# A change to a kernel

A Trainium2 kernel in raw Bass. Each change is traced through the code before it is run; then its result is given, and at the end why.

## The inputs

From the reference program:

~~~python
kernel_name = 'mk_vit_tower_postln_d2_tok_img256_r4_d77a67'
~~~

The reference program's inputs, by name, type and shape:

~~~text
x: float32 [8, 1, 1024, 64]
L0_tok_d_gamma_batched: float32 [1024, 1024]
L0_tok_Wq: float32 [64, 64]
L0_tok_bq: float32 [64]
L0_tok_Wk: float32 [64, 64]
L0_tok_bk: float32 [64]
L0_tok_Wv: float32 [64, 64]
L0_tok_bv: float32 [64]
L0_tok_Wo: float32 [64, 64]
L0_tok_bo: float32 [64]
L0_tok_prelu_a: float32 []
L0_attn_in_proj_w: float32 [256, 64]
L0_attn_conv_w: float32 [128, 1, 4]
L0_attn_conv_b: float32 [128]
L0_attn_sel_w: float32 [48, 128]
L0_attn_dt_w: float32 [128, 16]
L0_attn_dt_b: float32 [128]
L0_attn_A: float32 [128, 16]
L0_attn_D_param: float32 [128]
L0_attn_out_w: float32 [64, 128]
L0_ffn_gate_w: float32 [64, 16]
L0_ffn_gate_b: float32 [16]
L0_ffn_w1: float32 [16, 64, 128]
L0_ffn_w2: float32 [16, 64, 128]
L0_ffn_w3: float32 [16, 128, 64]
L1_attn_w_qkv: float32 [192, 64]
L1_attn_w_proj: float32 [64, 64]
L1_attn_b_proj: float32 [64]
L1_attn_rel_bias: float32 [127]
L1_ffn_route_id: int32 [64]
L1_ffn_Wi: float32 [128, 64]
L1_ffn_bi: float32 [128]
L1_ffn_Wr: float32 [2, 16, 128, 128]
L1_ffn_br: float32 [2, 16, 128]
L1_ffn_Ws: float32 [2, 1, 128, 128]
L1_ffn_bs: float32 [2, 1, 128]
L1_ffn_Wo: float32 [64, 128]
L1_ffn_bo: float32 [64]
~~~

## The kernel

This version passes the check below. Parts that the changes do not touch are left out, as marked.

~~~python
from contextlib import ExitStack
import numpy as np
import concourse.bass as bass
from concourse import mybir
F32 = mybir.dt.float32
BF16 = mybir.dt.bfloat16
I32 = mybir.dt.int32
ALU = mybir.AluOpType
ACT = mybir.ActivationFunctionType
AX = mybir.AxisListType
P = 128
B, T, D = 8, 1024, 64
PAIRS = B // 2
NT = T // P
CH = 512
NC = T // CH
E = 128
NS = 16
NX = 16
HID = 128
WS, H, HD = 64, 8, 8
NW = T // WS
LAYERS = 2
EPS = 1e-5
WCOL = HID + 1
PER = dict(
    x_loaded=16, w_routed=16 * LAYERS * 2 * NT, stored=16,
    q_ps=NC, k_ps=NC, vw_ps=2, qk_sb=2 * NC, vw_sb=2, scores=2 * NT, masked=2 * NT, retained=2 * NT,
    y_ready=2, yT_ps=2, h0_ready=2,
    xin_ps=2, xin_sb=2, z_ps=2, z_ready=2, conv_ready=2, xc_ready=2, sel_ps=2, dt_ps=2, sel_hi=2, sel_split=2,
# ... lines 31 to 37 stand in the diff
    proj_ps=NW // 2,
    f_in_ps=2, f0_ready=2, l0_ps=2, l1_ps=2, l0_first=1, l0_second=1, l1_first=1, l1_second=1, f_out_ps=1,
    r_ready=8, centred=8, squared=8, var_ps=8, ln_log=8, rstd=8, h_ready=8,
)
def build_tower(nc, i, out):
    with ExitStack() as ctx:
        def sb(name, shape, dt=F32):
            return ctx.enter_context(nc.sbuf_tensor(name, shape, dt))
        sem = {n: ctx.enter_context(nc.semaphore(n)) for n in PER}
        loaded = ctx.enter_context(nc.semaphore("loaded"))
# ... lines 48 to 53 stand in the diff
        dve_chain = ctx.enter_context(nc.semaphore("dve_chain"))
        act_chain = ctx.enter_context(nc.semaphore("act_chain"))
        pair_done = ctx.enter_context(nc.semaphore("pair_done"))
        decayT = sb("decayT", [P, NT, T])
        wq_bd = sb("wq_bd", [P, P])
        wk_bd = sb("wk_bd", [P, P])
        wvo_bd = sb("wvo_bd", [P, P])
        wvT = sb("wvT", [D, D])
        wo_tok = sb("wo_tok", [D, D])
        vec = sb("vec", [P, i["vec"].shape[1]])
        rows = sb("rows", [P, i["rows"].shape[1]])
        in_proj = sb("in_proj", [P, 2 * E])
        selT = sb("selT", [P, P])
        sel_dt = sb("sel_dt", [NS, E])
        dt_wT = sb("dt_wT", [NS, E])
# ... lines 69 to 76 stand in the diff
        av_bd = sb("av_bd", [P, P])
# ... lines 78 to 87 stand in the diff
        average = consts[:, 2 * P:3 * P]
        head_mask = consts[:, 3 * P:3 * P + H]
        order = consts[:, 3 * P + H:3 * P + H + NX]
        VEC = {n: k for k, n in enumerate(i["vec_names"])}
        def v(name, k=0):
            return vec[:, VEC[name] + k:VEC[name] + k + 1]
        vo_row = sb("vo_row", [P, P])
# ... lines 95 to 127 stand in the diff
        g1 = sb("g1", [P, NT * 2])
        g2 = sb("g2", [P, NT * 2])
        acc = y_tok
        vb = sb("vb", [P, NW, H // 2, 2, 2, HD + 1])
        qb = scratch[:, 8:10].rearrange("p a (w q) -> p (a w) q", q=P)
        rmax = sb("rmax", [P, 2, H])
        rsum = sb("rsum", [P, 2, H])
        ps = ctx.enter_context(nc.psum_tensor("ps", [P, 8, CH], F32))
        def banks(k, n=2):
            return ps[:, k:k + n, :].rearrange("p a b -> p (a b)")
# ... lines 138 to 140 left out
        def att_shift(w):
            return rs[:, (w % 2) * CH:(w % 2 + 1) * CH]
        def att_prob(w):
            return xc[:, 0, (w % 2) * CH:(w % 2 + 1) * CH]
        def att_probT(w):
            return zs[:, 0, (w % 2) * CH:(w % 2 + 1) * CH]
        def att_out(m):
            return xc[:, 1, (m % 2) * P:(m % 2 + 1) * P]
# ... lines 149 to 154 stand in the diff
            return scratch[:, 2 * l + g]
        def at(pair, name, n):
            return pair * PER[name] + n
        def link(e, chain, per_pair, pair, count, ins):
            count[0] += 1
            ins.then_inc(chain, 1)
# ... lines 161 to 192 stand in the diff
                for g in range(2):
                    for j in range(NT):
                        expert = sp.value_load(route[:, bass.ds(pair * (2 * NT) + (g * NT + j), 1)],
                                               min_val=0, max_val=NX - 1)
                        for l in range(LAYERS):
                            sp.dma_start(w_ring[:, l, g, j, :], table_dram[:, l, bass.ds(expert, 1), :])\
                              .then_inc(sem["w_routed"], 16)
                sp.wait_ge(sem["h_ready"], at(pair, "h_ready", 8))
                sp.dma_start(out[:, bass.ts(pair, T)], h[4][:, :]).then_inc(sem["stored"], 16)
# ... lines 202 to 236 stand in the diff
                    pool.wait_ge(sem["gated"], at(pair, "gated", k + 1))
                    if k >= 8:
                        pool.wait_ge(sem["summed"], at(pair, "summed", k - 7))
                    a = acc[:, 4 * c:4 * c + 4, g, :]
                    pool.tensor_tensor(a, a, gated_out(k), ALU.add).then_inc(sem["summed"], 1)
                for w in range(NW):
# ... lines 243 to 245 left out
                    pool.tensor_tensor(
                        att_shift(w).rearrange("p (a b) -> p a b", a=H),
                        att_bias(w).rearrange("p (a b) -> p a b", a=H),
                        rmax[:, w % 2, :].unsqueeze(2).to_broadcast([P, H, WS]),
# ... lines 250 to 256 stand in the diff
            pe.matmul(ps[:, 2, 0:E], sel_dt[:, :], dt_wT[:, :], start=True, stop=True).then_inc(fold_ps, 1)
            pe.wait_ge(fold_sb, 1)
            with pe.Fori(0, PAIRS) as pair:
                mm = pe.matmul
                def norm(k):
                    for c in range(NC):
                        cols = slice(c * CH, (c + 1) * CH)
                        pe.wait_ge(sem["r_ready"], at(pair, "r_ready", 2 * k + 2))
                        mm(ps[:, 4 + c, :], centre, res[:, cols], start=True, stop=True).then_inc(sem["centred"], 1)
                    for c in range(NC):
                        cols = slice(c * CH, (c + 1) * CH)
                        pe.wait_ge(sem["squared"], at(pair, "squared", 2 * k + c + 1))
                        mm(ps[:, 6 + c, :], average, sq[:, cols], start=True, stop=True).then_inc(sem["var_ps"], 1)
# ... lines 270 to 282 left out
                def scores(k):
                    g, s = divmod(k, NT)
                    half = slice(D * g, D * g + D)
                    pe.wait_ge(sem["qk_sb"], at(pair, "qk_sb", 2 * NC))
# ... lines 287 to 293 left out
                for k in range(2 * NT):
# ... lines 295 to 299 left out
                    for t in range(NT):
                        m = mm(ps[:, 4 + g, t * D:(t + 1) * D], scratch[:, k % 4, t * P:(t + 1) * P],
# ... lines 302 to 313 stand in the diff
                    if g:
                        pe.wait_ge(sem["xin_sb"], at(pair, "xin_sb", 1))
                    for c in range(NC):
                        m = mm(ps[:, c, :], in_proj[half, 0:E], h[0][half, c * CH:(c + 1) * CH], start=True, stop=True)
# ... lines 318 to 320 left out
                    for c in range(NC):
# ... lines 322 to 324 left out
                for g in range(2):
# ... lines 326 to 333 left out
                    for c in range(NC):
                        m = mm(ps[:, 6 + c, :], w_dt[:, :], xc[:, g, c * CH:(c + 1) * CH], start=True, stop=True)
                    m.then_inc(sem["dt_ps"], 1)
                def spread(k):
                    g, n = divmod(k, NS)
                    pe.wait_ge(sem["sel_split"], at(pair, "sel_split", 2))
                    pe.wait_ge(sem["z_ready"], at(pair, "z_ready", 2))
# ... lines 341 to 376 stand in the diff
                    m = mm(ps[:, 6, t * 2 * NX:(t + 1) * 2 * NX], h[1][:, t * P:(t + 1) * P], gate_bd[:, :],
                           start=True, stop=True)
                m.then_inc(sem["logit_ps"], 1)
# ... lines 380 to 392 stand in the diff
                    if k + 1 < 4 * NX:
                        hidden(k + 1)
                    pe.wait_ge(sem["hidden"], at(pair, "hidden", k + 1))
                    if k >= 2:
                        pe.wait_ge(sem["gated"], at(pair, "gated", k - 1))
                    for t in range(4):
                        m = mm(ps[:, 4 + k % 2, t * D:(t + 1) * D],
                               scratch[:, 3 + k % 3, t * P:(t + 1) * P], w3[:, e, :], start=True, stop=True)
                    m.then_inc(sem["expert_ps"], 1)
                pe.wait_ge(sem["summed"], at(pair, "summed", 4 * (NX - 1)))
# ... lines 403 to 407 left out
                pe.wait_ge(sem["h_ready"], at(pair, "h_ready", 4))
# ... lines 409 to 421 left out
                def att_scores(w):
                    pe.wait_ge(sem["q_blocks"], at(pair, "q_blocks", 2 * NC))
# ... lines 424 to 448 left out
                def att_out_turn(m_):
                    pe.wait_ge(sem["normed"], at(pair, "normed", 2 * m_ + 2))
                    pe.transpose(ps[:, 4 + m_ % 2, 3 * P:4 * P], att_out(m_), ident).then_inc(sem["outT_ps"], 1)
# ... lines 452 to 471 left out
                pe.wait_ge(sem["h_ready"], at(pair, "h_ready", 6))
                for g in range(2):
                    half = slice(D * g, D * g + D)
# ... lines 475 to 490 left out
                for g in range(2):
                    pe.wait_ge(sem["l1_first"], at(pair, "l1_first", 1))
                    pe.wait_ge(sem["l1_second"], at(pair, "l1_second", 1))
                    for c in range(NC):
                        m = mm(ps[D * g:D * g + D, c, :], foT[:, :], ffn_in(2, g)[:, c * CH:(c + 1) * CH],
                               start=True, stop=True)
                m.then_inc(sem["f_out_ps"], 1)
# ... lines 498 to 504 stand in the diff
            act.activation(wvo_bd[D:P, D:P], ps[D:P, 0, 0:D], ACT.Copy)
            for g in range(2):
                act.activation(vo_row[:, g * D:(g + 1) * D], ps[:, 1, 0:D], ACT.Copy)
            act.activation(w_dt[:, :], ps[:, 2, 0:E], ACT.Copy).then_inc(fold_sb, 1)
            with act.Fori(0, PAIRS) as pair:
                count[0] = 0
                def then(ins):
                    link(act, act_chain, per, pair, count, ins)
                def norm(k):
# ... lines 514 to 517 left out
                    for c in range(NC):
                        cols = slice(c * CH, (c + 1) * CH)
                        act.wait_ge(sem["var_ps"], at(pair, "var_ps", 2 * k + c + 1))
                        then(act.activation(rs[:, cols], ps[:, 6 + c, :], ACT.Ln, bias=v("eps")))
                        act.activation(rs[:, cols], rs[:, cols], ACT.Exp, scale=-0.5).then_inc(sem["rstd"], 1)
# ... lines 523 to 535 left out
                for g in range(2):
                    act.wait_ge(sem["xin_ps"], at(pair, "xin_ps", g + 1))
                    act.activation(xpad[:, g, 3:3 + T], banks(0), ACT.Copy).then_inc(sem["xin_sb"], 1)
                    act.wait_ge(sem["z_ps"], at(pair, "z_ps", g + 1))
                    act.activation(zs[:, g, :], banks(2), ACT.Silu).then_inc(sem["z_ready"], 1)
                for g in range(2):
                    act.wait_ge(sem["conv_ready"], at(pair, "conv_ready", g + 1))
                    act.activation(xc[:, g, :], scratch[:, g], ACT.Silu, bias=v("conv_b")).then_inc(sem["xc_ready"], 1)
# ... lines 544 to 549 stand in the diff
                    act.activation(scratch[:, 2 + g], scratch[:, 2 + g], ACT.Ln, bias=v("one")).then_inc(sem["dt_ln"], 1)
                act.wait_ge(sem["u_ready"], at(pair, "u_ready", 2))
                for k in range(2 * NS):
# ... lines 553 to 563 stand in the diff
                for k in range(4 * NX):
                    act.wait_ge(sem["hh_ps"], at(pair, "hh_ps", k + 1))
# ... lines 566 to 571 stand in the diff
                    for g in range(2):
                        half = slice(D * g, D * g + D)
                        act.activation(qb[half, NW // 2 * c:NW // 2 * (c + 1), D * g:D * g + WS],
                                       ps[half, c, :].rearrange("p (a b) -> p a b", b=WS), ACT.Copy,
                                       scale=float(HD) ** -0.5).then_inc(sem["q_blocks"], 1)
                act.wait_ge(sem["ak_ps"], at(pair, "ak_ps", 2))
                for hh in range(H):
                    act.activation(kb[:, :, hh, :], banks(2).rearrange("p (a b) -> p a b", b=WS), ACT.Copy,
                                   scale=head_mask[:, hh:hh + 1]).then_inc(sem["k_blocks"], 1)
                for s in range(NW + 4):
                    if s < NW:
# ... lines 583 to 585 left out
                        act.activation(att_prob(s), att_shift(s), ACT.Exp).then_inc(sem["att_exp"], 1)
                    if 0 <= s - 1 < NW:
# ... lines 588 to 591 left out
                        act.activation(att_probT(w), ps[:, 2 + w % 2, :], ACT.Copy).then_inc(sem["probT_sb"], 1)
# ... lines 593 to 600 left out
                for g in range(2):
                    act.wait_ge(sem["f_in_ps"], at(pair, "f_in_ps", g + 1))
                    act.activation(ffn_in(0, g), banks(2 * g), ACT.Relu, bias=v("bi")).then_inc(sem["f0_ready"], 1)
                for l in range(LAYERS):
                    act.wait_ge(sem["l0_ps" if l == 0 else "l1_ps"], at(pair, "l0_ps" if l == 0 else "l1_ps", 1))
                    for t in range(NT):
                        m = act.activation(ffn_in(l + 1, 0)[:, t * P:(t + 1) * P],
                                           ps[:, (4 if l == 0 else 0) + t // 4, (t % 4) * P:(t % 4 + 1) * P],
                                           ACT.Relu, bias=w_ring[:, l, 0, t, HID:HID + 1])
                    m.then_inc(sem["l0_first" if l == 0 else "l1_first"], 1)
                norm(3)
# ... lines 612 to 623 stand in the diff
                    link(dve, dve_chain, per, pair, count, ins)
                def norm(k):
                    for c in range(NC):
                        cols = slice(c * CH, (c + 1) * CH)
                        dve.wait_ge(sem["rstd"], at(pair, "rstd", 2 * k + c + 1))
                        m = dve.tensor_tensor(h[k + 1][:, cols], ps[:, 4 + c, :], rs[:, cols], ALU.mult)
                        m.then_inc(sem["h_ready"], 1)
                dve.wait_ge(pair_done, pair + 1)
                for c in range(2):
                    dve.wait_ge(sem["vw_ps"], at(pair, "vw_ps", c + 1))
                    dve.tensor_tensor(vw[:, 4 * c:4 * c + 4, :], ps[:, 6 + c, :].rearrange("p (a b) -> p a b", a=4),
# ... lines 635 to 645 stand in the diff
                    yn = y_neg[:, :, g, :]
                    then(dve.tensor_tensor(y, ps[:, 4 + g, :].rearrange("p (a b) -> p a b", a=NT),
                                           bo_row.unsqueeze(1).to_broadcast([P, NT, D]), ALU.add))
                    then(dve.tensor_scalar(yn, y, 0.0, v("prelu"), ALU.min, ALU.mult))
                    dve.scalar_tensor_tensor(out=y, in0=y, scalar=0.0, in1=yn, op0=ALU.max, op1=ALU.add)\
                       .then_inc(sem["y_ready"], 1)
                for g in range(2):
                    dve.wait_ge(sem["xin_sb"], at(pair, "xin_sb", g + 1))
# ... lines 654 to 661 left out
                for g in range(2):
                    dve.wait_ge(sem["sel_hi"], at(pair, "sel_hi", g + 1))
                    left = scratch[:, 6 + g]
# ... lines 665 to 669 left out
                    arg = scratch[:, 4 + g]
                    then(dve.tensor_scalar(arg, banks(6), v("dt_b"), None, ALU.add))
                    dve.scalar_tensor_tensor(out=scratch[:, 2 + g], in0=arg, scalar=-1.0, in1=arg,
                                             op0=ALU.mult, op1=ALU.min).then_inc(sem["dt_neg"], 1)
                for g in range(2):
                    dve.wait_ge(sem["dt_ln"], at(pair, "dt_ln", g + 1))
                    dve.scalar_tensor_tensor(out=dt[:, g, :], in0=scratch[:, 4 + g], scalar=0.0, in1=scratch[:, 2 + g],
                                             op0=ALU.max, op1=ALU.add).then_inc(sem["dt_ready"], 1)
                    dve.wait_ge(sem["dt_ready"], at(pair, "dt_ready", g + 1))
                    dve.tensor_tensor(u[:, g, :], dt[:, g, :], xc[:, g, :], ALU.mult).then_inc(sem["u_ready"], 1)
                dve.wait_ge(sem["u_ready"], at(pair, "u_ready", 2))
                def drive(k):
# ... lines 682 to 688 stand in the diff
                    g, n = divmod(k, NS)
                    if k + 1 < 2 * NS:
# ... lines 691 to 701 stand in the diff
                                                 in1=banks(6), op0=ALU.mult, op1=ALU.add).then_inc(sem["y_read"], 1)
                        dve.wait_ge(sem["y_read"], at(pair, "y_read", gg + 1))
                        dve.tensor_tensor(u[:, gg, :], xpad[:, gg, 3:3 + T], zs[:, gg, :], ALU.mult)\
                           .then_inc(sem["gated_y"], 1)
                for g in range(2):
                    half = slice(D * g, D * g + D)
# ... lines 708 to 713 stand in the diff
                    return t[:, :].unsqueeze(2).to_broadcast([P, G, NX])
                order_b = order.unsqueeze(1).to_broadcast([P, G, NX])
                then(dve.tensor_tensor(logits[:, :, :], ps[:, 6, 0:G * NX].rearrange("p (a b) -> p a b", a=G),
                                       gate_row.unsqueeze(1).to_broadcast([P, G, NX]), ALU.add))
                then(dve.tensor_reduce(m1[:, :], logits[:, :, :], AX.X, ALU.max))
                then(dve.tensor_tensor(hit[:, :, :], logits[:, :, :], wide(m1), ALU.is_equal))
                then(dve.tensor_tensor(hit[:, :, :], hit[:, :, :], order_b, ALU.mult))
                then(dve.tensor_reduce(mo[:, :], hit[:, :, :], AX.X, ALU.max))
# ... lines 722 to 726 left out
                dve.tensor_copy(g1[:, :], g2[:, :]).then_inc(sem["top_diff"], 1)
# ... lines 728 to 731 left out
                dve.wait_ge(sem["top_exp"], at(pair, "top_exp", 1))
# ... lines 733 to 739 left out
                def gate(k):
                    e, gc = divmod(k, 4)
                    g, c = divmod(gc, NC)
                    dve.wait_ge(sem["expert_ps"], at(pair, "expert_ps", k + 1))
                    if k >= 6:
                        dve.wait_ge(sem["summed"], at(pair, "summed", k - 5))
                    dve.tensor_tensor(gated_out(k) if e else acc[:, 4 * c:4 * c + 4, g, :],
                                      ps[:, 4 + k % 2, 0:4 * D].rearrange("p (a b) -> p a b", a=4),
                                      gates_v[:, 4 * c:4 * c + 4, g, e:e + 1].to_broadcast([P, 4, D]),
                                      ALU.mult).then_inc(sem["gated"], 1)
                for k in range(4 * NX):
                    dve.wait_ge(sem["silu_ready"], at(pair, "silu_ready", k + 1))
                    if k >= 3:
                        dve.wait_ge(sem["expert_ps"], at(pair, "expert_ps", k - 2))
                    dve.tensor_tensor(scratch[:, 3 + k % 3, 0:CH], scratch[:, k % 2, 0:CH], ps[:, 2 + k % 2, :],
                                      ALU.mult).then_inc(sem["hidden"], 1)
# ... lines 756 to 759 left out
                for c in range(NC):
                    cols = slice(c * CH, (c + 1) * CH)
                    dve.tensor_tensor(res[:, cols], h[1][:, cols], ps[:, c, :], ALU.add).then_inc(sem["r_ready"], 1)
                norm(1)
                dve.wait_ge(sem["h_ready"], at(pair, "h_ready", 4))
# ... lines 765 to 768 left out
                for a in range(2):
                    half = slice(D * a, D * a + D)
                    for g in range(2):
                        dve.tensor_copy(vb[half, :, :, g, a, 0:HD], av[half, :, g, :, :]).then_inc(sem["v_blocks"], 1)
                def att_norm(m_):
# ... lines 774 to 777 left out
                    for g in range(2):
                        half = slice(D * g, D * g + D)
# ... lines 780 to 782 left out
                    for g in range(2):
                        half = slice(D * g, D * g + D)
# ... lines 785 to 802 left out
                for c in range(NC):
                    cols = slice(c * CH, (c + 1) * CH)
                    dve.scalar_tensor_tensor(out=res[:, cols], in0=ps[:, 6 + c, :], scalar=v("b_proj"),
                                             in1=h[2][:, cols], op0=ALU.add, op1=ALU.add).then_inc(sem["r_ready"], 1)
                norm(2)
                for l in range(LAYERS):
                    dve.wait_ge(sem["l0_ps" if l == 0 else "l1_ps"], at(pair, "l0_ps" if l == 0 else "l1_ps", 2))
                    for t in range(NT):
                        m = dve.tensor_scalar(ffn_in(l + 1, 1)[:, t * P:(t + 1) * P],
                                              ps[:, (6 if l == 0 else 2) + t // 4, (t % 4) * P:(t % 4 + 1) * P],
                                              w_ring[:, l, 1, t, HID:HID + 1], 0.0, ALU.add, ALU.max)
                    m.then_inc(sem["l0_second" if l == 0 else "l1_second"], 1)
                dve.wait_ge(sem["f_out_ps"], at(pair, "f_out_ps", 1))
                for c in range(NC):
                    cols = slice(c * CH, (c + 1) * CH)
                    dve.scalar_tensor_tensor(out=res[:, cols], in0=ps[:, c, :], scalar=v("bo"),
                                             in1=h[3][:, cols], op0=ALU.add, op1=ALU.add).then_inc(sem["r_ready"], 1)
                norm(3)
# ... lines 821 to 829 stand in the diff
    import concourse.bacc as _bacc
    from concourse import mybir as _mybir
    from concourse.bass_utils import run_bass_kernel_spmd as _run
    a = {k: _np.asarray(x) for k, x in a.items()}
    f32 = _np.float32
    def col(x):
        x = x.reshape(-1)
# ... lines 837 to 848 left out
    windows = _np.lib.stride_tricks.sliding_window_view(a["L1_attn_rel_bias"], WS)[::-1]
    rows = _np.concatenate([
        _np.broadcast_to(a["L0_tok_bo"], (P, D)), _np.broadcast_to(a["L0_ffn_gate_b"], (P, NX)),
        _np.concatenate([windows, windows])], axis=1)
    part = _np.arange(P)
    same = (part[:, None] // D == part[None, :] // D).astype(f32)
    head = (part[:, None] % D // HD == _np.arange(H)[None, :]).astype(f32)
# ... lines 856 to 864 stand in the diff
    br = a["L1_ffn_br"].transpose(2, 0, 1)[..., None]
    arrays = dict(
        xT=a["x"].reshape(2, PAIRS, T, D).transpose(0, 3, 1, 2).reshape(P, PAIRS * T),
        decayT=a["L0_tok_d_gamma_batched"].T.reshape(NT, P, T).transpose(1, 0, 2),
        wq=a["L0_tok_Wq"], wk=a["L0_tok_Wk"], wvT=a["L0_tok_Wv"].T, wo_tok=a["L0_tok_Wo"],
# ... lines 870 to 876 stand in the diff
        .transpose(1, 0, 2).reshape(1, B * NT),
    )
    nc = _bacc.Bacc("TRN2", target_bir_lowering=False, num_devices=1)
    maps, ins = {}, {}
    for name, x in arrays.items():
        x = _np.ascontiguousarray(x)
        maps[f"in_{name}"] = x
        ins[name] = nc.dram_tensor(f"in_{name}", x.shape, _mybir.dt.from_np(x.dtype), kind="ExternalInput").ap()
# ... lines 885 to 890 left out
~~~

## The check

Each version is built for the chip and then run in the instruction-level simulator with its race detector on. The run must end, and the outputs must be finite and agree with the reference within bounds. A version can fail by a data race, a semaphore race, a deadlock, NaN or inf, wrong values, a read of memory that it has not written, or a refusal by the build. The simulator fills memory that was never written with NaN and refuses most reads of bytes that still belong to an earlier tile.

## Change 1, to the kernel above

~~~diff
--- before.py
+++ after.py
@@ -31,7 +31,7 @@
     dt_neg=2, dt_ln=2, dt_ready=2, u_ready=2,
     b_ps=2 * NS, c_ps=2 * NS, dA_ready=2 * NS, c_sb=2 * NS, dbu_ready=2 * NS, scanned=2 * NS, hc_ready=2 * NS,
     y_summed=2 * NS, y_read=2, gated_y=2, mamba_ps=2,
-    logit_ps=1, top_diff=1, top_exp=1, hh_ps=4 * NX, silu_ready=4 * NX, hidden=4 * NX, expert_ps=4 * NX,
+    logit_ps=1, x_split=1, top_diff=1, top_exp=1, hh_ps=4 * NX, silu_ready=4 * NX, hidden=4 * NX, expert_ps=4 * NX,
     gated=4 * NX, summed=4 * (NX - 1), moeT_ps=1,
     q_zero=2, aq_ps=NC, ak_ps=NC, av_ps=2, q_blocks=2 * NC, k_blocks=H, v_blocks=4, att_ps=NW, biased=NW, row_max=NW,
     shifted=NW, att_exp=NW, probT_ps=NW, probT_sb=NW, pv_ps=NW, normed=NW, outT_ps=NW // 2, outT_sb=NW // 2,
@@ -48,6 +48,12 @@
         zeroed = ctx.enter_context(nc.semaphore("zeroed"))
         fold_ps = ctx.enter_context(nc.semaphore("fold_ps"))
         fold_sb = ctx.enter_context(nc.semaphore("fold_sb"))
+        mix_loaded = ctx.enter_context(nc.semaphore("mix_loaded"))
+        decay_loaded = ctx.enter_context(nc.semaphore("decay_loaded"))
+        table_loaded = ctx.enter_context(nc.semaphore("table_loaded"))
+        w12_loaded = ctx.enter_context(nc.semaphore("w12_loaded"))
+        w12_split = ctx.enter_context(nc.semaphore("w12_split"))
+        padded = ctx.enter_context(nc.semaphore("padded"))
         table_stored = ctx.enter_context(nc.semaphore("table_stored"))
         shared_ready = ctx.enter_context(nc.semaphore("shared_ready"))
         table_ready = ctx.enter_context(nc.semaphore("table_ready"))
@@ -69,8 +75,9 @@
         w_dt = sb("w_dt", [P, E])
         out_wT = sb("out_wT", [P, D])
         gate_bd = sb("gate_bd", [P, 2 * NX])
-        w1 = sb("w1", [P, NX, HID])
-        w2 = sb("w2", [P, NX, HID])
+        w_a = sb("w_a", [P, 2, NX, HID], BF16)
+        w_b = sb("w_b", [P, 2, NX, HID], BF16)
+        w_c = [sb(f"w_c{g}", [P, 2, NX, HID], BF16) for g in range(2)]
         w3 = sb("w3", [P, NX, D])
         aq_bd = sb("aq_bd", [P, P])
         ak_bd = sb("ak_bd", [P, P])
@@ -78,10 +85,9 @@
         projT = sb("projT", [P, 2, D])
         fiT = sb("fiT", [P, HID])
         foT = sb("foT", [P, D])
-        wsT = sb("wsT", [P, LAYERS, HID])
         table_dram = nc.dram_tensor("routed_table", (P, LAYERS, NX, WCOL), F32, kind="Internal").ap()
         consts = sb("consts", [P, i["consts"].shape[1]])
-        pick = sb("pick", [P, 2 * NS, P], BF16)
+        pick = sb("pick", [P, 2 * NS], BF16)
         route = sb("route", [1, B * NT], I32)
         ident = consts[:, 0:P]
         centre = consts[:, P:2 * P]
@@ -95,33 +101,34 @@
         bo_row = rows[:, 0:D]
         gate_row = rows[:, D:D + NX]
         rel_row = rows[:, D + NX:D + NX + WS]
-        xT = sb("xT", [P, T])
+        bc = sb("bc", [P, 2, T], BF16)
+        xT = bc[:, :, :].bitcast(F32).rearrange("p a b -> p (a b)")
         even, odd = sb("h_even", [P, T]), sb("h_odd", [P, T])
         h = [even, odd, even, odd, even]
-        res = sb("res", [P, T])
-        sq = sb("sq", [P, T])
-        rs = sb("rs", [P, T])
-        y_tok = sb("y_tok", [P, NT, 2, D])
+        work = sb("work", [P, 4 * T + 32])
+        res, sq, rs = [work[:, k * T:(k + 1) * T] for k in range(3)]
+        y_tok = work[:, 3 * T:4 * T].rearrange("p (t g d) -> p t g d", t=NT, g=2)
         xpad = sb("xpad", [P, 2, T + 3])
         xc = sb("xc", [P, 2, T])
         zs = sb("zs", [P, 2, T])
-        bc = sb("bc", [P, 2, T], BF16)
         steps = sb("steps", [P, LAYERS * 2 * NT * WCOL])
         dt = steps[:, 0:2 * T].rearrange("p (g t) -> p g t", g=2)
         u = steps[:, 2 * T:4 * T].rearrange("p (g t) -> p g t", g=2)
-        scratch = sb("scratch", [P, 10, T])
+        scratch = sb("scratch", [P, 12, T])
         qk = dt
         vw = xc[:, 0, :].rearrange("p (a b) -> p a b", a=NT)
         y_neg = zs[:, 0, :].rearrange("p (t g d) -> p t g d", t=NT, g=2)
         w_ring = steps[:, :].rearrange("p (l g t c) -> p l g t c", l=LAYERS, g=2, t=NT)
-        table = scratch[:, 0:5].rearrange("p a b -> p (a b)")[:, 0:LAYERS * NX * WCOL]\
-            .rearrange("p (l e c) -> p l e c", l=LAYERS, e=NX)
-        logits = sb("logits", [P, NT * 2, NX])
-        logits2 = sb("logits2", [P, NT * 2, NX])
-        hit = sb("hit", [P, NT * 2, NX])
-        pick1 = sb("pick1", [P, NT * 2, NX])
-        pick2 = sb("pick2", [P, NT * 2, NX])
-        gates = sb("gates", [P, NT * 2, NX])
+        table = work[:, 0:LAYERS * NX * WCOL].rearrange("p (l e c) -> p l e c", l=LAYERS, e=NX)
+        wsT = scratch[:, 6, 0:LAYERS * HID].rearrange("p (l c) -> p l c", l=LAYERS)
+        w12 = [u, scratch[:, 8:10]]
+        x_a = xc[:, 0, :].bitcast(BF16).rearrange("p (g t) -> p g t", g=2)
+        x_b = xc[:, 1, :].bitcast(BF16).rearrange("p (g t) -> p g t", g=2)
+        x_part = zs[:, 0, :].bitcast(BF16).rearrange("p (k t) -> p k t", k=2)
+        x_left = zs[:, 1, :]
+        logits, logits2, hit, pick1, pick2, gates = [
+            scratch[:, 8 + k // 4, (k % 4) * 256:(k % 4 + 1) * 256].rearrange("p (g e) -> p g e", e=NX)
+            for k in range(6)]
         m1 = sb("m1", [P, NT * 2])
         m2 = sb("m2", [P, NT * 2])
         mo = sb("mo", [P, NT * 2])
@@ -149,6 +156,16 @@
         def att_outT(m):
             return zs[:, 1, (m % 2) * P:(m % 2 + 1) * P]
         kb = scratch[:, 0:8].rearrange("p a (w h k) -> p (a w) h k", w=2, h=H)
+        def dA_slot(k):
+            return scratch[:, k % 2]
+        def dbu_slot(k):
+            return scratch[:, 2 + k % 2]
+        def c_slot(k):
+            return scratch[:, 4 + k % 2]
+        def hs_slot(k):
+            return scratch[:, 6 + k % 3]
+        def hc_slot(k):
+            return scratch[:, 9 + k % 3]
         def gated_out(k):
             return scratch[:, 6 + k % 2, 0:4 * D].rearrange("p (a b) -> p a b", a=4)
         def ffn_in(l, g):
@@ -161,32 +178,31 @@
             e.wait_ge(chain, pair * per_pair + count[0])
         @block.sync
         def _(sp):
-            n = 0
-            sp.wait_ge(zeroed, 5)
+            sp.wait_ge(zeroed, 1)
+            for dst, src in [(wq_bd[0:D, 0:D], i["wq"]), (wq_bd[D:P, D:P], i["wq"]),
+                             (wk_bd[0:D, 0:D], i["wk"]), (wk_bd[D:P, D:P], i["wk"]),
+                             (vec[:, :], i["vec"]), (rows[:, :], i["rows"]),
+                             (wvT[:, :], i["wvT"]), (wo_tok[:, :], i["wo_tok"]),
+                             (sel_dt[:, :], i["sel_dt"]), (dt_wT[:, :], i["dt_wT"])]:
+                sp.dma_start(dst, src).then_inc(mix_loaded, 16)
+            for s in range(NT):
+                sp.dma_start(decayT[:, s, :], i["decayT"][:, s, :]).then_inc(decay_loaded, 16)
             for dst, src in [
-                (decayT[:, :, :], i["decayT"]), (wvT[:, :], i["wvT"]), (wo_tok[:, :], i["wo_tok"]),
-                (wq_bd[0:D, 0:D], i["wq"]), (wq_bd[D:P, D:P], i["wq"]),
-                (wk_bd[0:D, 0:D], i["wk"]), (wk_bd[D:P, D:P], i["wk"]),
-                (vec[:, :], i["vec"]), (rows[:, :], i["rows"]), (consts[:, :], i["consts"]),
-                (pick[:, :, :], i["pick"]), (in_proj[0:D, :], i["in_projT"]), (in_proj[D:P, :], i["in_projT"]),
-                (selT[:, :], i["selT"]), (sel_dt[:, :], i["sel_dt"]), (dt_wT[:, :], i["dt_wT"]),
-                (out_wT[:, :], i["out_wT"]),
+                (in_proj[0:D, :], i["in_projT"]), (in_proj[D:P, :], i["in_projT"]), (selT[:, :], i["selT"]),
+                (pick[:, :], i["pick"]), (out_wT[:, :], i["out_wT"]), (w3[:, :, :], i["w3"]),
+                (foT[:, :], i["foT"]), (fiT[0:D, :], i["fiT"]), (fiT[D:P, :], i["fiT"]),
                 (gate_bd[0:D, 0:NX], i["gate_w"]), (gate_bd[D:P, NX:2 * NX], i["gate_w"]),
-                (w1[0:D], i["w1"]), (w1[D:P], i["w1"]), (w2[0:D], i["w2"]), (w2[D:P], i["w2"]), (w3[:, :, :], i["w3"]),
                 (aq_bd[0:D, 0:D], i["aqT"]), (aq_bd[D:P, D:P], i["aqT"]),
                 (ak_bd[0:D, 0:D], i["akT"]), (ak_bd[D:P, D:P], i["akT"]),
                 (av_bd[0:D, 0:D], i["avT"]), (av_bd[D:P, D:P], i["avT"]),
-                (projT[0:D, 0, :], i["projT"]), (projT[D:P, 1, :], i["projT"]),
-                (fiT[0:D, :], i["fiT"]), (fiT[D:P, :], i["fiT"]), (foT[:, :], i["foT"]), (wsT[:, :, :], i["wsT"]),
-                (table, i["table"]), (route[:, :], i["route"]),
+                (projT[0:D, 0, :], i["projT"]), (projT[D:P, 1, :], i["projT"]), (route[:, :], i["route"]),
             ]:
                 sp.dma_start(dst, src).then_inc(loaded, 16)
-                n += 1
-            assert n == LOADS
-            sp.wait_ge(table_ready, 1 + LAYERS)
+            sp.wait_ge(table_ready, LAYERS)
             sp.dma_start(table_dram, table).then_inc(table_stored, 16)
             with sp.Fori(0, PAIRS) as pair:
                 sp.wait_ge(pair_done, pair + 1)
+                sp.wait_ge(mix_loaded, 16 * MIX_LOADS)
                 sp.dma_start(xT[:, :], i["xT"][:, bass.ts(pair, T)]).then_inc(sem["x_loaded"], 16)
                 sp.wait_ge(table_stored, 16)
                 sp.wait_ge(sem["h_ready"], at(pair, "h_ready", 2))
@@ -202,35 +218,52 @@
             sp.wait_ge(sem["stored"], 16 * PAIRS)
         @block.gpsimd
         def _(pool):
-            for tile in (wq_bd, wk_bd):
-                pool.memset(tile[:, :], 0.0).then_inc(zeroed, 1)
+            pool.memset(wq_bd[:, :], 0.0)
+            pool.memset(wk_bd[:, :], 0.0)
             pool.memset(gate_bd[:, :], 0.0)
             pool.memset(aq_bd[:, :], 0.0)
             pool.memset(ak_bd[:, :], 0.0)
-            pool.memset(av_bd[:, :], 0.0).then_inc(zeroed, 1)
+            pool.memset(av_bd[:, :], 0.0)
+            pool.memset(projT[:, :, :], 0.0)
             pool.memset(wvo_bd[:, :], 0.0).then_inc(zeroed, 1)
-            pool.memset(projT[:, :, :], 0.0).then_inc(zeroed, 1)
             pool.memset(vb[:, :, :, :, :, :], 0.0)
-            pool.memset(xpad[:, :, :], 0.0).then_inc(table_ready, 1)
-            pool.wait_ge(loaded, 16 * LOADS)
+            pool.memset(xpad[:, :, :], 0.0).then_inc(padded, 1)
+            pool.wait_ge(table_loaded, 16 * 3)
             for l in range(LAYERS):
-                both = wsT[:, l, :]
-                pool.tensor_tensor(both, both, ident, ALU.add).then_inc(shared_ready, 1)
+                pool.tensor_tensor(wsT[:, l, :], wsT[:, l, :], ident, ALU.add).then_inc(shared_ready, 1)
+            pool.wait_ge(mix_loaded, 16 * MIX_LOADS)
             pool.wait_ge(shared_ready, LAYERS)
             for l in range(LAYERS):
                 t = table[:, l, :, 0:HID]
                 pool.tensor_tensor(t, t, wsT[:, l, :].unsqueeze(1).to_broadcast([P, NX, HID]), ALU.add)
                 t = table[:, l, :, HID]
                 pool.tensor_scalar(t, t, v("bs", l), None, ALU.add).then_inc(table_ready, 1)
+            pool.wait_ge(table_ready, LAYERS)
+            pool.wait_ge(w12_loaded, 16 * 4)
+            for m in range(2):
+                w = w12[m].rearrange("p a b -> p (a b)").rearrange("p (e c) -> p e c", e=NX)
+                left = scratch[:, 10:12].rearrange("p a b -> p (a b)").rearrange("p (e c) -> p e c", e=NX)
+                pool.tensor_scalar(w_a[:, m], w, 1.0, 1.0, ALU.mult, ALU.mult).then_inc(w12_split, 1)
+                pool.wait_ge(w12_split, 5 * m + 1)
+                pool.tensor_tensor(left, w, w_a[:, m], ALU.subtract).then_inc(w12_split, 1)
+                pool.wait_ge(w12_split, 5 * m + 2)
+                pool.tensor_scalar(w_b[:, m], left, 1.0, 1.0, ALU.mult, ALU.mult).then_inc(w12_split, 1)
+                pool.wait_ge(w12_split, 5 * m + 3)
+                pool.tensor_tensor(w_c[0][0:D, m], left[0:D], w_b[0:D, m], ALU.subtract)
+                pool.tensor_scalar(w_c[1][0:D, m], w_a[0:D, m], 1.0, 1.0, ALU.mult, ALU.mult).then_inc(w12_split, 1)
+                pool.wait_ge(w12_split, 5 * m + 4)
+                pool.tensor_tensor(w_c[1][D:P, m], left[D:P], w_b[D:P, m], ALU.subtract)
+                pool.tensor_scalar(w_c[0][D:P, m], w_a[D:P, m], 1.0, 1.0, ALU.mult, ALU.mult).then_inc(w12_split, 1)
+                pool.wait_ge(w12_split, 5 * m + 5)
             with pool.Fori(0, PAIRS) as pair:
                 for g in range(2):
                     for n in range(NS):
                         k = g * NS + n
                         pool.wait_ge(sem["scanned"], at(pair, "scanned", k + 1))
                         pool.wait_ge(sem["c_sb"], at(pair, "c_sb", k + 1))
-                        if k >= 2:
-                            pool.wait_ge(sem["y_summed"], at(pair, "y_summed", k - 1))
-                        pool.tensor_tensor(scratch[:, 8 + k % 2], scratch[:, 6 + k % 2], scratch[:, 2 + k % 2],
+                        if k >= 3:
+                            pool.wait_ge(sem["y_summed"], at(pair, "y_summed", k - 2))
+                        pool.tensor_tensor(hc_slot(k), hs_slot(k), c_slot(k),
                                            ALU.mult).then_inc(sem["hc_ready"], 1)
                 for k in range(4, 4 * NX):
                     g, c = divmod(k % 4, NC)
@@ -250,7 +283,7 @@
                         ALU.subtract).then_inc(sem["shifted"], 1)
         @block.tensor
         def _(pe):
-            pe.wait_ge(loaded, 16 * LOADS)
+            pe.wait_ge(mix_loaded, 16 * MIX_LOADS)
             pe.matmul(ps[0:D, 0, 0:D], wvT[:, :], wo_tok[:, :], start=True, stop=True)
             pe.matmul(ps[D:P, 0, 0:D], wvT[:, :], wo_tok[:, :], start=True, stop=True)
             pe.matmul(ps[:, 1, 0:D], v("bv")[0:D].to_broadcast([D, P]), wo_tok[:, :], start=True, stop=True)
@@ -302,12 +335,14 @@
                                vw[:, s, D * g:D * g + D], start=(s == 0 and t == 0), stop=(s == NT - 1),
                                skip_group_check=True)
                     m.then_inc(sem["retained"], 1)
+                pe.wait_ge(table_loaded, 16 * 3)
                 for t in range(NT):
                     pe.wait_ge(sem["y_ready"], at(pair, "y_ready", 2))
                     m = pe.transpose(ps[:, 6 + t // 4, (t % 4) * P:(t % 4 + 1) * P],
                                      y_tok[:, t, :, :].rearrange("p a b -> p (a b)"), ident)
                     if t % 4 == 3:
                         m.then_inc(sem["yT_ps"], 1)
+                pe.wait_ge(loaded, 16 * LOADS)
                 for g in range(2):
                     half = slice(D * g, D * g + D)
                     pe.wait_ge(sem["h0_ready"], at(pair, "h0_ready", 2))
@@ -341,36 +376,41 @@
                     if k:
                         pe.wait_ge(sem["dbu_ready"], at(pair, "dbu_ready", k))
                     for c in range(NC):
-                        m = mm(ps[:, 2 + c, :], pick[:, n, :], bc[:, g, c * CH:(c + 1) * CH], start=True, stop=True)
+                        m = mm(ps[:, 2 + c, :], pick[:, n:n + 1].to_broadcast([P, P]), bc[:, g, c * CH:(c + 1) * CH], start=True, stop=True)
                     m.then_inc(sem["b_ps"], 1)
                     if k:
                         pe.wait_ge(sem["c_sb"], at(pair, "c_sb", k))
                     for c in range(NC):
-                        m = mm(ps[:, 4 + c, :], pick[:, NS + n, :], bc[:, g, c * CH:(c + 1) * CH],
+                        m = mm(ps[:, 4 + c, :], pick[:, NS + n:NS + n + 1].to_broadcast([P, P]), bc[:, g, c * CH:(c + 1) * CH],
                                start=True, stop=True)
                     m.then_inc(sem["c_ps"], 1)
-                spread(0)
-                for k in range(2 * NS):
+                def sum_states(k):
                     g, n = divmod(k, NS)
-                    if k + 1 < 2 * NS:
-                        spread(k + 1)
                     pe.wait_ge(sem["hc_ready"], at(pair, "hc_ready", k + 1))
                     if n == 0:
                         pe.wait_ge(sem["dt_neg"], at(pair, "dt_neg", 2))
                         if g:
                             pe.wait_ge(sem["y_read"], at(pair, "y_read", 1))
                     for c in range(NC):
-                        m = mm(ps[:, 6 + c, :], ident, scratch[:, 8 + k % 2, c * CH:(c + 1) * CH],
+                        m = mm(ps[:, 6 + c, :], ident, hc_slot(k)[:, c * CH:(c + 1) * CH],
                                start=(n == 0), stop=(n == NS - 1))
                     m.then_inc(sem["y_summed"], 1)
-                    if k in (NS + 2, 2 * NS - 1):
-                        gg = k // (2 * NS - 1)
-                        pe.wait_ge(sem["gated_y"], at(pair, "gated_y", gg + 1))
-                        pe.wait_ge(sem["xin_sb"], at(pair, "xin_sb", 2))
-                        for c in range(NC):
-                            m = mm(ps[D * gg:D * gg + D, c, :], out_wT[:, :], u[:, gg, c * CH:(c + 1) * CH],
-                                   start=True, stop=True)
-                        m.then_inc(sem["mamba_ps"], 1)
+                def project(g):
+                    pe.wait_ge(sem["gated_y"], at(pair, "gated_y", g + 1))
+                    pe.wait_ge(sem["xin_sb"], at(pair, "xin_sb", 2))
+                    for c in range(NC):
+                        m = mm(ps[D * g:D * g + D, c, :], out_wT[:, :], u[:, g, c * CH:(c + 1) * CH],
+                               start=True, stop=True)
+                    m.then_inc(sem["mamba_ps"], 1)
+                LAG = 2
+                for k in range(2 * NS + LAG):
+                    if k < 2 * NS:
+                        spread(k)
+                    if k >= LAG:
+                        sum_states(k - LAG)
+                    if k == NS + 4:
+                        project(0)
+                project(1)
                 norm(0)
                 pe.wait_ge(sem["h_ready"], at(pair, "h_ready", 2))
                 for t in range(NT):
@@ -380,13 +420,16 @@
                 def hidden(k):
                     e, gc = divmod(k, 4)
                     g, c = divmod(gc, NC)
-                    half = slice(D * g, D * g + D)
                     if k >= 2:
                         pe.wait_ge(sem["hidden"], at(pair, "hidden", k - 1))
                     cols = slice(c * CH, (c + 1) * CH)
-                    mm(ps[:, k % 2, :], w1[half, e, :], h[1][half, cols], start=True, stop=True)
-                    mm(ps[:, 2 + k % 2, :], w2[half, e, :], h[1][half, cols], start=True, stop=True)\
-                        .then_inc(sem["hh_ps"], 1)
+                    for m in range(2):
+                        for part, (w, x) in enumerate(((w_a, x_a), (w_b, x_a), (w_c[g], x_b))):
+                            last = mm(ps[:, 2 * m + k % 2, :], w[:, m, e, :], x[:, g, cols],
+                                      start=(part == 0), stop=(part == 2))
+                    last.then_inc(sem["hh_ps"], 1)
+                pe.wait_ge(w12_split, 10)
+                pe.wait_ge(sem["x_split"], at(pair, "x_split", 1))
                 hidden(0)
                 for k in range(4 * NX):
                     e = k // 4
@@ -498,7 +541,11 @@
                 norm(3)
         @block.scalar
         def _(act):
-            act.wait_ge(loaded, 16 * LOADS)
+            for dst, src in [(consts[:, :], i["consts"]), (wsT, i["wsT"]), (table, i["table"])]:
+                act.dma_start(dst, src).then_inc(table_loaded, 16)
+            for m, name in enumerate(("w1", "w2")):
+                for a in range(2):
+                    act.dma_start(w12[m][D * a:D * a + D], i[name]).then_inc(w12_loaded, 16)
             act.wait_ge(fold_ps, 1)
             count, per = [0], ACT_CHAIN
             act.activation(wvo_bd[0:D, 0:D], ps[0:D, 0, 0:D], ACT.Copy)
@@ -544,6 +591,7 @@
                 for g in range(2):
                     act.wait_ge(sem["sel_ps"], at(pair, "sel_ps", g + 1))
                     act.activation(bc[:, g, :], banks(4), ACT.Copy).then_inc(sem["sel_hi"], 1)
+                act.preload_act_table_set("natural_log_exp_and_others")
                 for g in range(2):
                     act.wait_ge(sem["dt_neg"], at(pair, "dt_neg", g + 1))
                     then(act.activation(scratch[:, 2 + g], scratch[:, 2 + g], ACT.Exp))
@@ -553,11 +601,11 @@
                     g, n = divmod(k, NS)
                     if k >= 2:
                         act.wait_ge(sem["scanned"], at(pair, "scanned", k - 1))
-                    act.activation(scratch[:, k % 2], dt[:, g, :], ACT.Exp, scale=v("A", n)).then_inc(sem["dA_ready"], 1)
+                    act.activation(dA_slot(k), dt[:, g, :], ACT.Exp, scale=v("A", n)).then_inc(sem["dA_ready"], 1)
                     act.wait_ge(sem["c_ps"], at(pair, "c_ps", k + 1))
                     if k >= 2:
                         act.wait_ge(sem["hc_ready"], at(pair, "hc_ready", k - 1))
-                    act.activation(scratch[:, 2 + k % 2], banks(4), ACT.Copy).then_inc(sem["c_sb"], 1)
+                    act.activation(c_slot(k), banks(4), ACT.Copy).then_inc(sem["c_sb"], 1)
                 norm(0)
                 act.wait_ge(sem["top_diff"], at(pair, "top_diff", 1))
                 act.activation(g2[:, :], g2[:, :], ACT.Exp).then_inc(sem["top_exp"], 1)
@@ -566,6 +614,7 @@
                     if k >= 2:
                         act.wait_ge(sem["hidden"], at(pair, "hidden", k - 1))
                     act.activation(scratch[:, k % 2, 0:CH], ps[:, k % 2, :], ACT.Silu).then_inc(sem["silu_ready"], 1)
+                act.preload_act_table_set("natural_log_exp_and_others")
                 norm(1)
                 for c in range(NC):
                     act.wait_ge(sem["aq_ps"], at(pair, "aq_ps", c + 1))
@@ -612,12 +661,11 @@
                 assert count[0] == per, count[0]
         @block.vector
         def _(dve):
-            dve.wait_ge(loaded, 16 * LOADS)
-            dve.wait_ge(table_ready, 1 + LAYERS)
+            dve.wait_ge(padded, 1)
             for a in range(2):
                 dve.memset(vb[D * a:D * a + D, :, :, :, a, HD:HD + 1], 1.0)
-            dve.wait_ge(table_stored, 16)
             dve.memset(m1[:, :], 0.0).then_inc(pair_done, 1)
+            dve.wait_ge(mix_loaded, 16 * MIX_LOADS)
             with dve.Fori(0, PAIRS) as pair:
                 count, per = [0], DVE_CHAIN
                 def then(ins):
@@ -635,11 +683,13 @@
                                       vo_row[:, :].unsqueeze(1).to_broadcast([P, 4, P]), ALU.add)\
                        .then_inc(sem["vw_sb"], 1)
                 for k in range(2 * NT):
+                    dve.wait_ge(decay_loaded, 16 * (min(k, NT - 1) + 1))
                     dve.wait_ge(sem["scores"], at(pair, "scores", k + 1))
                     if k >= 4:
                         dve.wait_ge(sem["retained"], at(pair, "retained", k - 3))
                     dve.tensor_tensor(scratch[:, k % 4], banks(2 * (k % 2)), decayT[:, k % NT, :], ALU.mult)\
                        .then_inc(sem["masked"], 1)
+                dve.wait_ge(table_stored, 16)
                 for g in range(2):
                     dve.wait_ge(sem["retained"], at(pair, "retained", (g + 1) * NT))
                     y = y_tok[:, :, g, :]
@@ -682,7 +732,7 @@
                     dve.wait_ge(sem["b_ps"], at(pair, "b_ps", k + 1))
                     if k >= 2:
                         dve.wait_ge(sem["scanned"], at(pair, "scanned", k - 1))
-                    dve.tensor_tensor(scratch[:, 4 + k % 2], u[:, k // NS, :], banks(2), ALU.mult)\
+                    dve.tensor_tensor(dbu_slot(k), u[:, k // NS, :], banks(2), ALU.mult)\
                        .then_inc(sem["dbu_ready"], 1)
                 drive(0)
                 for k in range(2 * NS):
@@ -691,11 +741,11 @@
                         drive(k + 1)
                     dve.wait_ge(sem["dA_ready"], at(pair, "dA_ready", k + 1))
                     dve.wait_ge(sem["dbu_ready"], at(pair, "dbu_ready", k + 1))
-                    if k >= 2:
-                        dve.wait_ge(sem["hc_ready"], at(pair, "hc_ready", k - 1))
-                    dve.tensor_tensor_scan(scratch[:, 6 + k % 2], scratch[:, k % 2], scratch[:, 4 + k % 2], 0.0,
+                    if k >= 3:
+                        dve.wait_ge(sem["hc_ready"], at(pair, "hc_ready", k - 2))
+                    dve.tensor_tensor_scan(hs_slot(k), dA_slot(k), dbu_slot(k), 0.0,
                                            ALU.mult, ALU.add).then_inc(sem["scanned"], 1)
-                    if k in (NS, 2 * NS - 1):
+                    if k in (NS + 1, 2 * NS - 1):
                         gg = k // (2 * NS - 1)
                         dve.wait_ge(sem["y_summed"], at(pair, "y_summed", (gg + 1) * NS))
                         dve.scalar_tensor_tensor(out=xpad[:, gg, 3:3 + T], in0=xc[:, gg, :], scalar=v("D"),
@@ -708,6 +758,17 @@
                     dve.wait_ge(sem["mamba_ps"], at(pair, "mamba_ps", g + 1))
                     dve.tensor_tensor(res[half, :], h[0][half, :], banks(0)[half], ALU.add).then_inc(sem["r_ready"], 1)
                 norm(0)
+                dve.wait_ge(sem["h_ready"], at(pair, "h_ready", 2))
+                then(dve.tensor_copy(x_part[:, 0, :], h[1][:, :]))
+                then(dve.tensor_tensor(x_left, h[1][:, :], x_part[:, 0, :], ALU.subtract))
+                then(dve.tensor_copy(x_part[:, 1, :], x_left))
+                for g in range(2):
+                    own, other = slice(D * g, D * g + D), slice(D * (1 - g), D * (1 - g) + D)
+                    dve.tensor_copy(x_a[own, g, :], x_part[own, 0, :])
+                    dve.tensor_copy(x_b[own, g, :], x_part[own, 0, :])
+                    dve.tensor_copy(x_a[other, g, :], x_part[own, 1, :])
+                    m = dve.tensor_tensor(x_b[other, g, :], x_left[own], x_part[own, 1, :], ALU.subtract)
+                m.then_inc(sem["x_split"], 1)
                 dve.wait_ge(sem["logit_ps"], at(pair, "logit_ps", 1))
                 G = NT * 2
                 def wide(t):
@@ -821,9 +882,10 @@
                 dve.wait_ge(sem["stored"], at(pair, "stored", 16))
                 dve.memset(m1[:, :], 0.0).then_inc(pair_done, 1)
                 assert count[0] == per, count[0]
-LOADS = 38
+MIX_LOADS = 10
+LOADS = 20
 ACT_CHAIN = 10
-DVE_CHAIN = 43
+DVE_CHAIN = 46
 def kernel(**a):
     import ml_dtypes
     import numpy as _np
@@ -856,9 +918,9 @@
     consts = _np.concatenate([
         _np.eye(P, dtype=f32), _np.eye(P, dtype=f32) - same / D, same / D, head,
         _np.broadcast_to(NX - _np.arange(NX, dtype=f32), (P, NX))], axis=1)
-    pick = _np.zeros((P, 2 * NS, P), ml_dtypes.bfloat16)
+    pick = _np.zeros((P, 2 * NS), ml_dtypes.bfloat16)
     for q in (0, 2, 3):
-        pick[32 * q + _np.arange(2 * NS), _np.arange(2 * NS), :] = 1
+        pick[32 * q + _np.arange(2 * NS), _np.arange(2 * NS)] = 1
     sel = a["L0_attn_sel_w"]
     qkv = a["L1_attn_w_qkv"]
     wr = a["L1_ffn_Wr"].transpose(3, 0, 1, 2)
@@ -870,7 +932,8 @@
         vec=_np.concatenate(columns, axis=1), rows=rows, consts=consts, pick=pick,
         in_projT=a["L0_attn_in_proj_w"].T, selT=_np.concatenate([sel[NS:]] * 4).T, sel_dt=sel[:NS],
         dt_wT=a["L0_attn_dt_w"].T, out_wT=a["L0_attn_out_w"].T, gate_w=a["L0_ffn_gate_w"],
-        w1=a["L0_ffn_w1"].transpose(1, 0, 2), w2=a["L0_ffn_w2"].transpose(1, 0, 2), w3=a["L0_ffn_w3"].transpose(1, 0, 2),
+        w1=a["L0_ffn_w1"].transpose(1, 0, 2).reshape(D, 2, T), w2=a["L0_ffn_w2"].transpose(1, 0, 2).reshape(D, 2, T),
+        w3=a["L0_ffn_w3"].transpose(1, 0, 2),
         aqT=qkv[0:D].T, akT=qkv[D:2 * D].T, avT=qkv[2 * D:3 * D].T, projT=a["L1_attn_w_proj"].T,
         fiT=a["L1_ffn_Wi"].T, foT=a["L1_ffn_Wo"].T, wsT=a["L1_ffn_Ws"].reshape(LAYERS, HID, HID).transpose(2, 0, 1),
         table=_np.concatenate([wr, br], axis=3), route=a["L1_ffn_route_id"].reshape(2, PAIRS, NT)
~~~

### Trace

1. The hunks, in order.
   - PER gains `x_split=1`. Six plain semaphores are added: `mix_loaded`, `decay_loaded`, `table_loaded`, `w12_loaded`, `w12_split`, `padded`.
   - `w1`/`w2` become bf16 `w_a`, `w_b`, `w_c[0..1]`. `wsT` becomes a view of `scratch[:, 6]`, and `pick` shrinks to `[P, 2*NS]`.
   - `xT` aliases `bc`. `res`, `sq`, `rs`, `y_tok` become slices of `work`, and `table` aliases all of `work`. `scratch` grows to 12 rows. `w12 = [u, scratch[:, 8:10]]`. The logits family lies in scratch 8 and 9; `x_a`, `x_b`, `x_part`, `x_left` lie in xc and zs.
   - Slot helpers are added for dA, dbu, c, hs and hc.
   - SP: loads split over `mix_loaded`, eight `decay_loaded` slices, and `loaded`.
   - Pool: fewer `zeroed` increments, table folding, the w12 split, and three hc slots.
   - PE: new waits, broadcast `pick`, `sum_states` at a lag of 2, `project`, three-part `hidden`.
   - ACT: issues loads and preloads table sets. DVE: new waits, slots and x split. Host: constants and array shapes.

2. Counts. `mix_loaded` gets four q/k loads and six more, 10 = MIX_LOADS. `loaded` gets in_proj 2, selT, pick, out_wT, w3 (6), foT and fiT 2 (9), gate 2 (11), aq/ak/av 6 (17), projT 2, route: 20 = LOADS. Three new `then` calls on DVE turn 43 into 46. `w12_split` gets five per m, 10 in all, matching `pe.wait_ge(w12_split, 10)`. These close.

3. Space per partition, in bytes. decayT 32768; six `[P,P]` weight tiles 3072; wvT and wo_tok 512; rows 576; in_proj 1024; selT, sel_dt, dt_wT, w_dt 2048; out_wT 256; gate_bd 128; the four bf16 tiles 32768; w3 4096; projT, fiT, foT 1280; consts 1632; pick 64; route 256; vo_row 512; bc 4096; even and odd 8192; work 16512; xpad 8216; xc and zs 16384; steps 16512; scratch 49152; five small tiles 320; vb 9216; rmax and rsum 128. The sum is 209720, against about 208 KiB. `vec` and any small hidden tile fit in the remaining space of about 3,100 unless vec has some 800 columns. No refusal here.

4. Views. `table` needs 2*16*129 = 4128 words, exactly `4*T + 32`. `bc` as fp32 gives 2*512 = 1024 words for `xT`. Each `w12[m]` is 2048 words = 16*128, and the host reshapes w1 to `(D, 2, T)`. `pick[:, n:n+1].to_broadcast([P, P])` is a step-0 stationary operand, the form also used for `v("bv")[0:D].to_broadcast`. The bf16 operands of `hidden` feed fp32 PSUM with K = 128.

5. Does `consts`, now outside `loaded`, arrive before its readers? PE has `pe.wait_ge(table_loaded, 16 * 3)` before the transposes. Pool waits the same total before adding `ident`. DVE's `order` read follows `table_stored`, which follows Pool's `table_ready`. ACT's `head_mask` read follows PE work. Closed.

6. Is `work` free when y_tok is written? `dve.wait_ge(table_stored, 16)` precedes the first y write. That store waited for `table_ready` = 2, and both table adds precede the increments. Closed. xpad and vb are covered by `padded`, which DVE waits before the first `pair_done`.

7. `decay_loaded`: eight DMAs are issued back to back, each `.then_inc(decay_loaded, 16)`, with no wait between them. DVE does `dve.wait_ge(decay_loaded, 16 * (min(k, NT - 1) + 1))`: 16 at k = 0, 64 at k = 3, 128 at k = 7 and after. Can the wait for 16 be met by something other than slice 0? All eight may be in flight at once. The Trainium skill's page "DMA: Bandwidth & Descriptors" says a DMA's increments come from up to 16 engines finishing independently, and that with two DMAs in flight on one semaphore a threshold can be passed by the later one's completions. With slice 0 at 15 and slice 1 at 1 the count is 16, while part of `decayT[:, 0, :]` has not landed.
   Does another wait cover it? DVE waits `mix_loaded` in full, but those are ten other DMAs. The waits ahead of `scores` name xT and mix loads, and none of them names `decay_loaded`. So for k = 0 to 6 in pair 0 different increments may be able to meet the wait. Only k = 7 and after, at 128, is a total. The suspicion stands.

8. `w12[0] = u`: ACT's DMAs write u, Pool reads it under `pool.wait_ge(w12_loaded, 16 * 4)`. DVE writes `u[:, g, :]` after `dt_ready`. What orders Pool's reads before that write? `w12_split` is waited only by Pool and by PE ahead of `hidden(0)`. `table_stored` hangs on `table_ready`, which Pool raises before the split. Pool's first increment after the split is `hc_ready` in the Fori, which needs `scanned`, later than the u write. A new semaphore cannot stand in lines the diff leaves unchanged. So the DVE write of u is unordered with Pool's read and with the load itself. Likewise scan k = 2 writes `hs_slot(2)` = scratch 8, part of `w12[1]`, and its `hc_ready` wait only starts at k >= 3. This is a data race, later in the run than step 7.

9. The scan pipeline. Loop k = 17 on PE: `spread(17)`, then `sum_states(15)`. DVE at k = 17 runs `drive(18)`, needing b_ps 19 from PE loop 18; `spread(18)` needs dbu_ready 18, given by `drive(17)` in DVE's k = 16. Then `sum_states(16)` waits y_read 1; DVE gives it after scan 17, whose hc_ready 15 is met, and y_summed 16 from loop 17. `project(0)` at loop 20 waits gated_y 1, given after that. The last trips, 32 and 33, only sum. No cycle. The hs slot of k is freed by hc_ready k-2, and the hc slot by y_summed k-2, each the count for k-3. Closed.

10. x split. `x_a` own rows hold the high part, other rows the middle; `x_b` own rows high, other rows the remainder. Against `w_c[g]` (own rows third part, other rows `w_a`) the three products add up properly. The chained copies are linked by `then`. PE waits `x_split`. Who clears `qb` (scratch 8 and 9, now also `gates`) is in left-out lines; nothing rests on it.

11. Weighing: two orderings are likely missing. The partial waits on `decay_loaded` come first, at DVE's first mask in pair 0, and are likely a wait that other DMAs' increments can satisfy. The u and scratch-8 races come later, with no ordering on any schedule. The forecast is a semaphore race first; if same-queue DMAs were taken as ordered, the data race on `u` would be reported instead.

Verdict before the run: it fails with a semaphore race (chance of passing: 7 in 100).

### Result

The version failed with a data race.

~~~text
RaceCondition: Single-core race (core 0)
WRITE(steps) without proper synchronization with prior op READ(steps) which is Pool instruction #23, but this WRITE is only synchronized with Pool instructions through #21.
Prior Instruction I-545 :  PL TensorTensor wait:S[w12_split]>=1 out=[dt.float32@scratch_set+10240:[[12288, 128], [1, 2048]]] in=[dt.float32@steps_set+2048:[[4128, 128], [1, 2048]], dt.bfloat16@w_a_set:[[4096, 128], [1, 2048]]] op=AluOpType.subtract  update:S[w12_split]++1
Current Instruction I-4568 : DVE TensorTensor wait:S[dt_ready]>=R[DVE_tmp_4380] out=[dt.float32@steps_set+2048:[[4128, 128], [1, 1024]]] in=[dt.float32@steps_set:[[4128, 128], [1, 1024]], dt.float32@xc_set:[[2048, 128], [1, 1024]]] op=AluOpType.mult  update:S[u_ready]++1
~~~

## Trying a fix

Step 8 found it: I-545 is Pool's `left` subtraction for m = 0, reading `w12[0]`, which is `u` at steps+2048; I-4568 is DVE's `u` product, ordered only through Pool #21, not #23. The patch makes DVE wait for the whole split, and turns step 7's partial waits into a total.

~~~diff
--- before.py
+++ after.py
@@ -684,5 +684,5 @@
                        .then_inc(sem["vw_sb"], 1)
                 for k in range(2 * NT):
-                    dve.wait_ge(decay_loaded, 16 * (min(k, NT - 1) + 1))
+                    dve.wait_ge(decay_loaded, 16 * NT)
                     dve.wait_ge(sem["scores"], at(pair, "scores", k + 1))
                     if k >= 4:
@@ -723,4 +723,5 @@
                                              op0=ALU.mult, op1=ALU.min).then_inc(sem["dt_neg"], 1)
                 for g in range(2):
+                    dve.wait_ge(w12_split, 10)
                     dve.wait_ge(sem["dt_ln"], at(pair, "dt_ln", g + 1))
                     dve.scalar_tensor_tensor(out=dt[:, g, :], in0=scratch[:, 4 + g], scalar=0.0, in1=scratch[:, 2 + g],
~~~

The count of 10 follows every Pool read of `u`, scratch 8 and 9 and `left`, so the product and the scan into `hs_slot(2)` are both ordered. The split waits only for DMAs and Pool's own increments, so no cycle forms; the count is never reset. The decay wait becomes a total of 128 without more semaphores. The main risk is a further overlap in left-out lines, such as the clearing of `qb` over `gates`. Chance of passing: 72 in 100.

The patched version passed the check.

The run confirms a missing order between the split and DVE's write of `u`; a chip run was not made. The `w12_split` wait cures it. It too asks for more than `u` needs: Pool's last read of `w12[0]` is the subtraction that raises the count to 2, and the scan's write of scratch 8 is ordered by other waits. The total wait on `decay_loaded` asks for more than masks 0 to 6 in pair 0 need. No run tested that hunk alone.

## Why change 1 failed

The code and the message decide it: no semaphore path led from Pool's split read to DVE's write. The Trainium skill's architecture page says engines run in parallel and synchronize only through semaphores, so a chip could overwrite `w1` before it is split (not run). Before the change `w1` and `w2` had their own tiles, and Pool read neither in the printed code.

The trace in hindsight. Step 8 found the reported pair and said nothing ordered it. Step 11 went wrong by placing step 7 first: "a wait that other DMAs' increments can satisfy". The check reported the later pair.

On DVE all sixteen masks of pair 0 stand before the reported write of `u`, and the failing run reported nothing at them, so the expected semaphore race did not show. The Trainium skill's DMA page counts it a hazard on a chip when several DMAs in flight share one semaphore.

Step 8's second race, scan k = 2 writing scratch 8 against Pool's read of `w12[1]`, was a false step, and step 11 repeated it. On DVE `drive(3)` stands before that scan and waits for `b_ps` 4. PE raises that count in `spread(3)`, after `sum_states(0)` has waited for `hc_ready` 1, and Pool raises `hc_ready` only after the split. The step looked only at the scan's own `hc_ready` wait. The scan was thus already ordered without the added wait. The space sum of step 3 recounts to 209720 bytes, and the counts of step 2 hold.

To carry over. When one-time weight preparation borrows a buffer that the main loop writes, look for a chain of waits from the last reader of the borrowed bytes to the loop's first writer. The chain may pass through other engines, but an increment that the reading engine raises before that read is not enough. A suspected hazard that stands earlier in the run need not be the one that the check reports.
